# A change to a kernel

A Trainium2 kernel in raw Bass for eight cores. Each change is traced through the code before it is run; then its result is given, and at the end why.

## The inputs

From the reference program:

~~~python
kernel_name = 'mk_seq_postln_d1_jaxref_1024_ce3937'
def setup_inputs(seed: int = 0):
    np.random.seed(seed)
    _w = jnp.asarray
    def _L0_attn_setup():
        import jax, jax.numpy as jnp
        import numpy as np
        HEADS = 16
        NUM_CHUNKS = 8
        key = jax.random.key(seed)
        ks = jax.random.split(key, 6)
        B, T, C = (4, 4096, 1024)
        s = 1.0 / np.sqrt(C)
        x = jax.random.normal(ks[0], (B, T, C), jnp.float32)
        Wqkv = jax.random.normal(ks[1], (3 * C, C), jnp.float32) * s
        Wout = jax.random.normal(ks[2], (C, C), jnp.float32) * s
        bout = jnp.zeros((C,), jnp.float32)
        Wl1 = jax.random.normal(ks[3], (64, 1), jnp.float32)
        bl1 = jnp.zeros((64,), jnp.float32)
        Wl2 = jax.random.normal(ks[4], (HEADS, 64), jnp.float32) * 0.125
        bl2 = jnp.zeros((HEADS,), jnp.float32)
        return dict(x=x, Wqkv=Wqkv, Wout=Wout, bout=bout, Wl1=Wl1, bl1=bl1, Wl2=Wl2, bl2=bl2)
    _L0_attn_in = _L0_attn_setup()
    def _L0_ffn_setup():
        import jax, jax.numpy as jnp
        import numpy as np
        E = 8
        key = jax.random.key(seed)
        k0, k1, k2, k3 = jax.random.split(key, 4)
        B, S, H, F = (4, 4096, 1024, 4096)
        x = jax.random.normal(k0, (B, S, H), jnp.float32)
        Wr = jax.random.normal(k1, (E, H), jnp.float32) * 0.02
        W1 = jax.random.normal(k2, (E, H, F), jnp.float32) * 0.02
        b1 = jnp.zeros((E, F), jnp.float32)
        W2 = jax.random.normal(k3, (E, F, H), jnp.float32) * 0.02
        b2 = jnp.zeros((E, H), jnp.float32)
        return {'x': x, 'Wr': Wr, 'W1': W1, 'b1': b1, 'W2': W2, 'b2': b2}
    _L0_ffn_in = _L0_ffn_setup()
    _d = {
        "L0_attn_x": _L0_attn_in["x"],
        "L0_attn_Wqkv": _L0_attn_in["Wqkv"],
        "L0_attn_Wout": _L0_attn_in["Wout"],
        "L0_attn_bout": _L0_attn_in["bout"],
        "L0_attn_Wl1": _L0_attn_in["Wl1"],
        "L0_attn_bl1": _L0_attn_in["bl1"],
        "L0_attn_Wl2": _L0_attn_in["Wl2"],
        "L0_attn_bl2": _L0_attn_in["bl2"],
        "L0_ffn_Wr": _L0_ffn_in["Wr"],
        "L0_ffn_W1": _L0_ffn_in["W1"],
        "L0_ffn_b1": _L0_ffn_in["b1"],
        "L0_ffn_W2": _L0_ffn_in["W2"],
        "L0_ffn_b2": _L0_ffn_in["b2"],
    }
    _x0 = _d["L0_attn_x"]
    _d["L0_attn_x"] = jax.random.normal(jax.random.fold_in(jax.random.key(seed), 1), (8, 2048, 1024), dtype=_x0.dtype)
    del _x0
    return _d
~~~

## The kernel

This version passes the check below. Parts that the changes do not touch are left out, as marked.

~~~python
import numpy as np
import ml_dtypes
import concourse.bass as bass
import concourse.mybir as mybir
from concourse.bass_utils import run_bass_kernel_spmd
F32 = mybir.dt.float32
BF16 = mybir.dt.bfloat16
I32 = mybir.dt.int32
AF = mybir.ActivationFunctionType
ALU = mybir.AluOpType
AX = mybir.AxisListType
T = 2048
C = 1024
H = 16
FF = 4096
NE = 8
EPS = 1e-5
MAGIC = 0x5F1FFFF9
K1 = 0.703952253
K2 = 2.38924456
NP = 32
NU = 64
NT = 16
HS = 70
SEM_NAMES = (
    "cst", "lc", "c_id", "bout_in", "b2_in", "pos", "iota", "logpos", "h1", "small",
    "lam_mm", "lam", "lamb_mm", "lamb",
    "tr_mm", "tr_out", "b6_mm", "b6_out", "b7_mm", "b7_out", "sc_mm", "av_mm", "av_out",
    "mx", "ex", "rc", "psc", "xb", "bn", "mv", "lnv", "rs", "nw", "nrm", "nrmb",
    "h_mm", "gelu", "y_mm", "z2", "rt_mm", "rt_sb", "rtt_mm", "rsm", "rex", "p7", "nmr",
    "x1id", "xb2", "bn2", "mv2", "lnv2", "rs2", "nrm2",
) + tuple(f"wq{j}" for j in range(8)) + tuple(f"wk{j}" for j in range(8)) \
  + tuple(f"wv{n}" for n in range(4)) + tuple(f"wo{n}" for n in range(4)) \
  + tuple(f"xt{b}{n}" for b in range(2) for n in range(4)) \
  + tuple(f"lam_st{i}" for i in range(4)) + tuple(f"lam_in{i}" for i in range(4)) \
  + tuple(f"xr_in{i}" for i in range(6)) + tuple(f"z_st{i}" for i in range(6)) \
  + tuple(f"w1img{i}" for i in range(4)) + tuple(f"w2img{i}" for i in range(8)) \
  + tuple(f"w1_in{i}" for i in range(4)) + tuple(f"w2_in{i}" for i in range(8)) \
  + tuple(f"x1_in{i}" for i in range(2)) + tuple(f"out{i}" for i in range(4))
WO_HS = [23 + 2 * w for w in range(16)] + [57, 59, 61, 63, 64, 65, 66, 67]
WO_BY_HS = {i: w for w, i in enumerate(WO_HS)}
# ... lines 42 to 45 left out
SLOT = [(t + 2) % 6 for t in range(NT)]
TURN = [SLOT[:t].count(SLOT[t]) for t in range(NT)]
def x_chunk_at(i):
    s, r = divmod(i - 2, 16)
    return (s + 1, r // 2) if 1 <= s <= 2 and r in (0, 2, 4, 6) else None
TR_USERS = []
B6_USERS = []
B7_USERS = []
for i in range(HS):
    g, odd = divmod(i, 2)
    if i >= 6:
        TR_USERS.append(("t", i - 6))
    if not odd:
        if g < NP:
            B6_USERS.append(("q", g))
            B7_USERS.append(("k", g))
    else:
        if g == 0:
            B6_USERS.append(("v", 0))
        if g + 1 < NP:
            B6_USERS.append(("v", g + 1))
    if i in WO_BY_HS:
        B7_USERS.append(("wo", WO_BY_HS[i]))
    if i in X1_BY_HS:
        TR_USERS.append(("x1", X1_BY_HS[i]))
B7_USERS += [("wo", w) for w in range(24, 32)]
TR_USERS += [("x1", t) for t in range(11, 16)]
TR_AT = {b: n + 1 for n, b in enumerate(TR_USERS)}
B6_AT = {b: n + 1 for n, b in enumerate(B6_USERS)}
B7_AT = {b: n + 1 for n, b in enumerate(B7_USERS)}
def build_nc():
    nc = bass.Bass("TRN2", target_bir_lowering=False, dynamic_dma_scratch_size=16384)
    x_d = nc.dram_tensor("x", [T, C], F32, kind="ExternalInput")
    xt_d = nc.dram_tensor("xt", [4, 128, 4096], F32, kind="ExternalInput")
    wqk_d = nc.dram_tensor("wqk", [16, 128, 1024], F32, kind="ExternalInput")
    wv_d = nc.dram_tensor("wv", [4, 128, 2048], F32, kind="ExternalInput")
    wo_d = nc.dram_tensor("wo", [4, 128, 2048], F32, kind="ExternalInput")
    bout_d = nc.dram_tensor("bout", [C], F32, kind="ExternalInput")
    cst_d = nc.dram_tensor("cst", [128, 160], F32, kind="ExternalInput")
    lc_d = nc.dram_tensor("lc", [128, 344], F32, kind="ExternalInput")
    w1_d = nc.dram_tensor("w1", [C, FF], F32, kind="ExternalInput")
    w2_d = nc.dram_tensor("w2", [FF, C], F32, kind="ExternalInput")
    b2_d = nc.dram_tensor("b2", [C], F32, kind="ExternalInput")
    out_d = nc.dram_tensor("out", [T, C], F32, kind="ExternalOutput")
    w1img_d = nc.dram_tensor("w1img", [128, 32768], BF16, kind="Internal")
    w2img_d = nc.dram_tensor("w2img", [128, 32768], BF16, kind="Internal")
    lam_d = nc.dram_tensor("lamd", [H, T], F32, kind="Internal")
    z1_d = nc.dram_tensor("z1d", [T, C], F32, kind="Internal")
    ident_bf_d = nc.inline_tensor(np.eye(128, dtype=ml_dtypes.bfloat16), name="cidbf")
    A = nc.alloc_sbuf_tensor
    at = nc.alloc_sbuf_tensor_at
    identbf = A("identbf", [128, 128], BF16)
    cst = A("cst_sb", [128, 160], F32)
    wrT = A("wrT", [128, 64], BF16)
    mv = A("mv", [128, 32], F32)
    rstd = A("rstd", [128, 16], F32)
# ... lines 102 to 120 left out
    a_x1T = nc.lookup_mloc(x1T).addr
# ... lines 122 to 124 left out
    a_w2 = nc.lookup_mloc(w2sb).addr
    w1r = at("w1r", [128, 24576], BF16, offset=a_wq)
    xT = at("xT", [128, 8192], BF16, offset=a_h)
    qT = at("qT", [128, 2048], BF16, offset=a_h + 16384)
    kT = at("kT", [128, 2048], BF16, offset=a_h + 20480)
    vtok = at("vtok", [128, 4096], BF16, offset=a_h + 24576)
    pex = at("pex", [128, 4096], BF16, offset=a_w2)
    pts = at("pts", [128, 2048], BF16, offset=a_w2 + 8192)
    lams = at("lams", [128, 2048], F32, offset=a_w2 + 12288)
    x1bf = at("x1bf", [128, 2048], BF16, offset=a_w2 + 28672)
    woT = at("woT", [128, 8192], BF16, offset=a_w2 + 32768)
    aoT = at("aoT", [128, 8192], BF16, offset=a_w2 + 49152)
    xring = at("xring", [128, 4096], F32, offset=a_w1f)
    h1 = at("h1", [64, 2048], F32, offset=a_x1T)
    lamrow = at("lamrow", [16, 2048], F32, offset=a_x1T + 8192)
    iota = at("iota_sb", [64, 512], F32, offset=a_x1T + 16384)
    lc = at("lc_sb", [128, 344], F32, offset=a_x1T + 18432)
    wl1col, bl1col, bl2col, bl2rep = lc[0:64, 272:273], lc[0:64, 273:274], lc[0:16, 274:275], lc[:, 275:277]
    identf = cst[:, 32:160]
    sc_ps = nc.alloc_psum_tensor("sc_ps", [128, 2048], F32)
    tr_ps = nc.alloc_psum_tensor("tr_ps", [128, 1024], BF16)
    av_ps = nc.alloc_psum_tensor("av_ps", [128, 512], F32)
    b6_ps = nc.alloc_psum_tensor("b6_ps", [128, 512], F32)
    b7_ps = nc.alloc_psum_tensor("b7_ps", [128, 512], F32)
    y_ps = (tr_ps[:, :].bitcast(F32), av_ps[:, :], b6_ps[:, :], b7_ps[:, :])
    sem = {s: nc.alloc_semaphore(name=s) for s in SEM_NAMES}
    def ap(t, row, np_, p0, c0, *dims):
        return bass.AP(t, p0 * row + c0, [[row, np_], *[list(d) for d in dims]])
    def xa(t, jh=None):
        buf, o = (xring, SLOT[t] * 1024) if SLOT[t] < 4 else (xres, (SLOT[t] - 4) * 1024)
        if jh is None:
            return buf[:, o:o + 1024]
        return buf[:, o + jh * 512:o + jh * 512 + 512]
    def xf(t, jh=None):
        o = (t % 2) * 1024
        if jh is None:
            return xres[:, o:o + 1024]
        return xres[:, o + jh * 512:o + jh * 512 + 512]
    def rows(d, t):
        return bass.AP(d, t * 128 * 1024, [[1024, 128], [1, 1024]])
    def w1_at(f, cc):
        fb, f8 = divmod(f, 8)
        if fb == 3:
            return w1f[:, cc * 1024 + f8 * 128:cc * 1024 + f8 * 128 + 128]
        o = fb * 8192 + cc * 1024 + f8 * 128
        return w1r[:, o:o + 128]
    W2_PLACE = (0, 1, 2, 4, 5, 6, 7, 3)
    def w2_at(f, jh):
        o = W2_PLACE[f // 4] * 4096 + (f % 4) * 1024 + jh * 512
        return w2sb[:, o:o + 512]
    def sync_program(e):
        e.dma_start(cst[:, :], cst_d.ap()).then_inc(sem["cst"], 16)
        e.dma_start(identbf[:, :], ident_bf_d.ap()).then_inc(sem["c_id"], 16)
        for s in range(4):
            e.wait_ge(sem["lam"], s + 1)
            e.dma_start(bass.AP(lam_d, s * 512, [[T, 16], [1, 512]]),
                        ap(lamrow, 2048, 16, 0, s * 512, (1, 512))).then_inc(sem[f"lam_st{s}"], 16)
            if s == 0:
                e.wait_ge(sem["lam_st0"], 16)
                lam_load(e, 2)
                lam_load(e, 3)
        e.dma_start(bbc[:, :], bass.AP(bout_d, 0, [[0, 128], [1, 1024]])).then_inc(sem["bout_in"], 16)
        for s in range(1, 4):
            e.wait_ge(sem[f"lam_st{s}"], 16)
        for step in range(36):
            if step + 4 < NP:
                e.wait_ge(sem["b7_out"], B7_AT[("k", step)])
                lam_load(e, step + 4)
            if 5 <= step < 11:
                xa_load(e, step - 5)
            if step in Z1_STEP:
                z1_store(e, Z1_STEP[step])
            if step - 3 in Z1_STEP and Z1_STEP[step - 3] + 6 < NT:
                xa_load(e, Z1_STEP[step - 3] + 6)
            if step == 31:
                e.wait_ge(sem["b6_mm"], B6_AT[("v", 31)])
                e.wait_ge(sem["b7_mm"], B7_AT[("k", 31)])
                for fb in range(3):
                    e.wait_ge(sem[f"w1img{fb}"], 128)
                    e.dma_start(w1r[:, fb * 8192:fb * 8192 + 8192],
                                bass.AP(w1img_d, fb * 8192, [[32768, 128], [1, 8192]])).then_inc(sem[f"w1_in{fb}"], 16)
        for t in range(11, 14):
            z1_store(e, t)
# ... lines 208 to 210 left out
        e.wait_ge(sem["w1img3"], 128)
        e.dma_start(w1f[:, :], bass.AP(w1img_d, 3 * 8192, [[32768, 128], [1, 8192]])).then_inc(sem["w1_in3"], 16)
        z1_store(e, 14)
        e.wait_ge(sem["b7_mm"], B7_AT[("wo", 31)])
        for n in range(3, 7):
            w2_load(e, n)
        z1_store(e, 15)
        e.wait_ge(sem["xb"], 16)
        e.dma_start(bbc[:, :], bass.AP(b2_d, 0, [[0, 128], [1, 1024]])).then_inc(sem["b2_in"], 16)
        e.wait_ge(sem["tr_mm"], TR_AT[("x1", 15)])
        w2_load(e, 7)
# ... lines 222 to 231 left out
                e.wait_ge(sem[f"out{2 * (t % 2)}"], 16 * (t // 2 + 1))
                e.wait_ge(sem[f"out{2 * (t % 2) + 1}"], 16 * (t // 2 + 1))
                e.dma_start(xf(t), rows(z1_d, t + 2)).then_inc(sem[f"x1_in{t % 2}"], 16)
        for n in range(4):
            e.wait_ge(sem[f"out{n}"], 128)
        e.nop()
    def lam_load(e, g):
        s, p = divmod(g, 8)
        for hh in range(2):
            e.dma_start(ap(lams, 2048, 64, 64 * hh, (g % 4) * 512, (1, 512)),
                        bass.AP(lam_d, (2 * p + hh) * T + s * 512, [[0, 64], [1, 512]])).then_inc(sem[f"lam_in{g % 4}"], 16)
    def z1_store(e, t):
        e.wait_ge(sem["b7_out"], B7_AT[("wo", 2 * t + 1)])
        e.dma_start(rows(z1_d, t), xa(t)).then_inc(sem[f"z_st{SLOT[t]}"], 16)
    def xa_load(e, t):
        if t >= 6:
            e.wait_ge(sem["nrm"], t - 5)
            e.wait_ge(sem[f"z_st{SLOT[t]}"], 16 * TURN[t])
        e.dma_start(xa(t), rows(x_d, t)).then_inc(sem[f"xr_in{SLOT[t]}"], 16)
    def w2_load(e, n):
        e.wait_ge(sem[f"w2img{n}"], 64)
        e.dma_start(w2sb[:, W2_PLACE[n] * 4096:W2_PLACE[n] * 4096 + 4096],
                    bass.AP(w2img_d, n * 4096, [[32768, 128], [1, 4096]])).then_inc(sem[f"w2_in{n}"], 16)
    def xt_load(e, s, n):
        o = (s % 2) * 4096 + n * 1024
        e.dma_start(xT[:, o:o + 1024], bass.AP(xt_d, s * 128 * 4096 + n * 1024, [[4096, 128], [1, 1024]])).then_inc(
            sem[f"xt{s % 2}{n}"], 16)
    def wq_load(e, j):
        e.dma_start(wqkvT[:, j * 1024:j * 1024 + 1024], bass.AP(wqk_d, j * 128 * 1024, [[1024, 128], [1, 1024]])).then_inc(
            sem[f"wq{j}"], 16)
    def wk_load(e, j):
        e.dma_start(wqkvT[:, (8 + j) * 1024:(8 + j) * 1024 + 1024],
                    bass.AP(wqk_d, (8 + j) * 128 * 1024, [[1024, 128], [1, 1024]])).then_inc(sem[f"wk{j}"], 16)
    def wv_load(e, n):
        e.dma_start(wqkvT[:, 16384 + n * 2048:16384 + n * 2048 + 2048],
                    bass.AP(wv_d, n * 128 * 2048, [[2048, 128], [1, 2048]])).then_inc(sem[f"wv{n}"], 16)
    def wo_load(e, n):
        e.dma_start(woT[:, n * 2048:n * 2048 + 2048],
                    bass.AP(wo_d, n * 128 * 2048, [[2048, 128], [1, 2048]])).then_inc(sem[f"wo{n}"], 16)
    def gpsimd_program(e):
        wq_load(e, 0)
        e.iota(iota[:, :], [[1, 512]], base=0, channel_multiplier=0,
               allow_small_or_imprecise_dtypes=True).then_inc(sem["iota"], 1)
        for n in range(4):
            xt_load(e, 0, n)
# ... lines 277 to 293 left out
        for i in range(HS):
            g, odd = divmod(i, 2)
            u = i - 4
            if x_chunk_at(i) is not None:
                s, n = x_chunk_at(i)
                if n == 0:
                    e.wait_ge(sem["b6_mm"], B6_AT[("q", 8 * (s - 2) + 7)])
                    e.wait_ge(sem["b7_mm"], B7_AT[("k", 8 * (s - 2) + 7)])
                xt_load(e, s, n)
            if i in LN1_BY_HS:
                nmr_1(e, LN1_BY_HS[i])
            if 10 <= i < 62:
                image_dma(e, i - 10)
            if 0 <= u < NU:
                e.wait_ge(sem["rc"], u + 1)
                for j in range(4):
                    q = pex[:, (u % 4) * 1024 + j * 256:(u % 4) * 1024 + j * 256 + 256]
                    k = e.tensor_scalar(q, q, rr[:, (u % 2) * 4 + j:(u % 2) * 4 + j + 1], 1.0, ALU.mult, ALU.mult)
                k.then_inc(sem["psc"], 1)
            if i >= 17 and i % 4 == 1:
                add_bout(e, (i - 17) // 4)
        for t in range(14, 16):
            add_bout(e, t)
        e.wait_ge(sem["b7_out"], B7_AT[("k", 31)])
        e.wait_ge(sem["tr_mm"], TR_AT[("t", 63)])
        e.wait_ge(sem["av_mm"], 64)
        for f in range(12):
            e.dma_start(w2sb[:, f * 1024:f * 1024 + 1024],
                        bass.AP(w2_d, f * 128 * C, [[C, 128], [1, 1024]])).then_inc(sem[f"w2_in{f // 4}"], 16)
        for t in range(12, 16):
            nmr_1(e, t)
    def nmr_1(e, t):
        if t < 12:
            e.wait_ge(sem["rs"], t + 1)
        else:
            e.wait_ge(sem["nw"], 9 * (t - 11))
        e.tensor_scalar(nmr[:, t:t + 1], mv[:, 2 * t:2 * t + 1], rstd[:, t:t + 1], -1.0, ALU.mult, ALU.mult).then_inc(sem["nmr"], 1)
    def image_dma(e, n):
        if n < 32:
            fb, cc = divmod(n, 8)
            e.dma_start(bass.AP(w1img_d, fb * 8192 + cc * 1024, [[32768, 128], [1, 1024]]),
                        bass.AP(w1_d, cc * 128 * FF + fb * 1024, [[FF, 128], [1, 1024]])).then_inc(sem[f"w1img{fb}"], 16)
        else:
            f = n - 20
            e.dma_start(bass.AP(w2img_d, f * 1024, [[32768, 128], [1, 1024]]),
                        bass.AP(w2_d, f * 128 * C, [[C, 128], [1, 1024]])).then_inc(sem[f"w2img{f // 4}"], 16)
    def add_bout(e, t):
        if t == 0:
            e.wait_ge(sem["bout_in"], 16)
        e.wait_ge(sem[f"xr_in{SLOT[t]}"], 16 * (TURN[t] + 1))
        e.tensor_tensor(xa(t), xa(t), bbc[:, :], ALU.add).then_inc(sem["xb"], 1)
    def tensor_program(e):
        def mm(out, lhsT, rhs, start, stop):
            return e.matmul(out, lhsT, rhs, start=start, stop=stop, skip_group_check=True)
        def tr_bank(unit):
            if TR_AT[unit] > 1:
                e.wait_ge(sem["tr_out"], TR_AT[unit] - 1)
        def b6_bank(unit):
            if B6_AT[unit] > 1:
                e.wait_ge(sem["b6_out"], B6_AT[unit] - 1)
        def b7_bank(unit):
            if B7_AT[unit] > 1:
                e.wait_ge(sem["b7_out"], B7_AT[unit] - 1)
        def eight(dst, src):
            for cc in range(8):
                i = e.transpose(dst[:, cc * 128:cc * 128 + 128], src(cc), identbf[:, :])
            return i
        def x1_transpose(t):
            tr_bank(("x1", t))
            if t < 12:
                e.wait_ge(sem["nrm"], t + 1)
            else:
                e.wait_ge(sem["nrmb"], t - 11)
            o = (t % 2) * 1024
            eight(tr_ps, lambda cc: x1bf[:, o + cc * 128:o + cc * 128 + 128]).then_inc(sem["tr_mm"], 1)
        def xt_ready(s, n):
            e.wait_ge(sem[f"xt{s % 2}{n}"], 16 * (s // 2 + 1))
        def xT_at(s, cc, c0, n):
            o = (s % 2) * 4096 + cc * 512 + c0
            return xT[:, o:o + n]
        def q_unit(g):
            s, p = divmod(g, 8)
            b6_bank(("q", g))
            if s == 0:
                e.wait_ge(sem[f"wq{p}"], 16)
            for cc in range(8):
                if p == 0 and cc % 2 == 0:
                    xt_ready(s, cc // 2)
                i = mm(b6_ps[:, :], wqkvT[:, p * 1024 + cc * 128:p * 1024 + cc * 128 + 128], xT_at(s, cc, 0, 512), cc == 0, cc == 7)
            i.then_inc(sem["b6_mm"], 1)
        def k_unit(g):
            s, p = divmod(g, 8)
            b7_bank(("k", g))
            if s == 0:
                e.wait_ge(sem[f"wk{p}"], 16)
            for cc in range(8):
                o = (8 + p) * 1024 + cc * 128
                i = mm(b7_ps[:, :], wqkvT[:, o:o + 128], xT_at(s, cc, 0, 512), cc == 0, cc == 7)
            i.then_inc(sem["b7_mm"], 1)
        def v_unit(m):
            s, r = divmod(m, 8)
# ... lines 395 to 414 left out
        def wo_unit(w):
            s, r = divmod(w, 8)
            tt, jh = divmod(r, 2)
            b7_bank(("wo", w))
            if r == 0:
                e.wait_ge(sem["av_out"], 16 * s + 16)
            for cc in range(8):
                if w < 2 and cc % 4 == 0:
                    e.wait_ge(sem[f"wo{2 * jh + cc // 4}"], 16)
                o = (s % 2) * 4096 + cc * 512 + tt * 128
                i = mm(b7_ps[:, :], aoT[:, o:o + 128], woT[:, jh * 4096 + cc * 512:jh * 4096 + cc * 512 + 512], cc == 0, cc == 7)
            i.then_inc(sem["b7_mm"], 1)
        def score_unit(u):
            g, c = divmod(u, 2)
            e.wait_ge(sem["b6_out"], B6_AT[("q", g)])
            e.wait_ge(sem["b7_out"], B7_AT[("k", g)])
            if u >= 2:
                e.wait_ge(sem["ex"], u - 1)
            else:
                e.wait_ge(sem["lam"], 4)
            o = (g % 4) * 512 + c * 256
            for qb in range(2):
                for hh in range(2):
                    i = mm(sc_ps[:, (u % 2) * 1024 + hh * 512 + qb * 256:(u % 2) * 1024 + hh * 512 + qb * 256 + 256],
                           ap(qT, 2048, 64, 64 * hh, o + qb * 128, (1, 128)),
                           ap(kT, 2048, 64, 64 * hh, o, (1, 256)), True, True)
            i.then_inc(sem["sc_mm"], 1)
        def p_transpose(u):
            tr_bank(("t", u))
            e.wait_ge(sem["psc"], u + 1)
            if u == 0:
                e.wait_ge(sem["c_id"], 16)
            for hh in range(2):
                for kb in range(2):
                    for qb in range(2):
                        o = (u % 4) * 1024 + (hh * 2 + qb) * 256 + kb * 128
                        d = (hh * 2 + kb) * 256 + qb * 128
                        i = e.transpose(tr_ps[:, d:d + 128], pex[:, o:o + 128], identbf[:, :])
            i.then_inc(sem["tr_mm"], 1)
        def av_unit(u):
# ... lines 455 to 457 left out
            if u:
                e.wait_ge(sem["av_out"], u)
            e.wait_ge(sem["b6_out"], B6_AT[("v", 4 * n + 2 * c + 1 if n else 2 * (g // 2) + c)])
            for kb in range(2):
                for hh in range(2):
# ... lines 463 to 482 left out
        def y_unit(gi, tt, jh):
# ... lines 484 to 488 left out
            for f in range(32):
                if n < 2 and f % 4 == 0:
                    e.wait_ge(sem[f"w2_in{f // 4}"], 64 if f < 12 else 16)
                if tt == 0 and jh == 0:
                    e.wait_ge(sem["gelu"], 32 * gi + f + 1)
# ... lines 494 to 497 left out
        def router_scores():
            e.wait_ge(sem["tr_out"], TR_AT[("x1", 15)])
            e.wait_ge(sem["b7_out"], B7_AT[("wo", 31)])
            e.wait_ge(sem["small"], 1)
            for cc in range(8):
                for s in range(4):
                    i = mm(ap(b7_ps, 512, 8, 32 * s, 0, (1, 512)), wrT[:, cc * 8:cc * 8 + 8],
                           x1T[:, s * 4096 + cc * 512:s * 4096 + cc * 512 + 512], cc == 0, cc == 7)
            i.then_inc(sem["rt_mm"], 1)
        def router_back():
            e.wait_ge(sem["rt_sb"], 1)
            e.wait_ge(sem["cst"], 16)
            for tt in range(4):
                i = e.transpose(b6_ps[:, tt * 128:tt * 128 + 128], lsc[:, tt * 128:tt * 128 + 128], identf)
            i.then_inc(sem["rtt_mm"], 1)
        def lam_unit(s):
            e.wait_ge(sem["h1"], s + 1)
            if s >= 2:
                e.wait_ge(sem["lamb"], s - 1)
            i = mm(ap(sc_ps, 2048, 16, 0, s * 512, (1, 512)), lc[0:64, 0:16], h1[:, s * 512:s * 512 + 512], True, True)
            i.then_inc(sem["lam_mm"], 1)
        def lam_rows(p):
            mm(sc_ps[:, (2 + p) * 512:(2 + p) * 512 + 512], lc[0:64, 16 + p * 128:16 + p * 128 + 128], h1[:, 0:512], True, True).then_inc(
                sem["lamb_mm"], 1)
        e.wait_ge(sem["lc"], 16)
        e.wait_ge(sem["h1"], 1)
        lam_rows(0)
        lam_rows(1)
        lam_unit(0)
        for i in range(HS):
            g, odd = divmod(i, 2)
            u = i - 4
            if 0 <= u < NU:
                score_unit(u)
            if not odd and g < NP:
                q_unit(g)
            if odd:
                if g == 0:
                    v_unit(0)
                if g + 1 < NP:
                    v_unit(g + 1)
            if 0 <= u - 2 < NU:
                p_transpose(u - 2)
            if not odd:
                if g == 0:
                    lam_unit(1)
                if g < NP:
                    k_unit(g)
                if g == 0:
                    lam_unit(2)
                    lam_unit(3)
            if i in WO_BY_HS:
                wo_unit(WO_BY_HS[i])
            if 0 <= u - 2 < NU:
                av_unit(u - 2)
            if i in X1_BY_HS:
                x1_transpose(X1_BY_HS[i])
# ... lines 555 to 576 left out
    def scalar_program(e):
        e.dma_start(lc[:, :], lc_d.ap()).then_inc(sem["lc"], 16)
        e.wait_ge(sem["pos"], 2)
        e.wait_ge(sem["iota"], 1)
        e.activation(h1[:, 0:512], iota[:, :], AF.Ln, bias=posb[0:64, 0:1], scale=1.0).then_inc(sem["logpos"], 1)
        e.wait_ge(sem["lc"], 16)
        e.wait_ge(sem["logpos"], 1)
        e.activation(h1[:, 0:512], h1[:, 0:512], AF.Relu, bias=bl1col, scale=wl1col).then_inc(sem["h1"], 1)
        for s in range(1, 4):
            e.activation(h1[:, s * 512:s * 512 + 512], iota[:, :], AF.Ln, bias=posb[0:64, s:s + 1], scale=1.0).then_inc(sem["logpos"], 1)
        e.wait_ge(sem["logpos"], 4)
        for s in range(1, 4):
            e.activation(h1[:, s * 512:s * 512 + 512], h1[:, s * 512:s * 512 + 512], AF.Relu,
                         bias=bl1col, scale=wl1col).then_inc(sem["h1"], 1)
        for p in range(2):
            e.wait_ge(sem["lamb_mm"], p + 1)
            e.activation(lams[:, p * 512:p * 512 + 512], sc_ps[:, (2 + p) * 512:(2 + p) * 512 + 512], AF.Sigmoid,
                         bias=bl2rep[:, p:p + 1], scale=1.0).then_inc(sem["lamb"], 1)
        for s in range(4):
            e.wait_ge(sem["lam_mm"], s + 1)
            e.activation(lamrow[:, s * 512:s * 512 + 512], ap(sc_ps, 2048, 16, 0, s * 512, (1, 512)), AF.Sigmoid,
                         bias=bl2col, scale=1.0).then_inc(sem["lam"], 1)
            if s == 0:
                q_out(e, 0)
        for i in range(HS):
            g, odd = divmod(i, 2)
            u = i - 4
            if i in LN1_BY_HS:
                rstd_rows(e, LN1_BY_HS[i])
            if 0 <= u < NU:
                e.wait_ge(sem["mx"], u + 1)
                if u >= 4:
                    e.wait_ge(sem["tr_mm"], TR_AT[("t", u - 4)])
                if u >= 2:
                    e.wait_ge(sem["rc"], u - 1)
                exp_part(e, u, 0)
# ... lines 613 to 647 left out
    def rstd_rows(e, t):
        e.wait_ge(sem["mv"], t + 1)
        e.activation(lnt[:, 2:3], mv[:, 2 * t + 1:2 * t + 2], AF.Ln, bias=posb[:, 4:5], scale=1.0).then_inc(sem["lnv"], 1)
        e.wait_ge(sem["lnv"], t + 1)
        e.activation(rstd[:, t:t + 1], lnt[:, 2:3], AF.Exp, scale=-0.5).then_inc(sem["rs"], 1)
    def ln1_act(e, t):
        e.wait_ge(sem["nmr"], t + 1)
        if t >= 2:
            e.wait_ge(sem["tr_mm"], TR_AT[("x1", t - 2)])
        e.activation(x1bf[:, (t % 2) * 1024:(t % 2) * 1024 + 1024], xa(t), AF.Identity, bias=nmr[:, t:t + 1],
                     scale=rstd[:, t:t + 1]).then_inc(sem["nrm"], 1)
    def rstd_out(e, t):
        e.wait_ge(sem["mv2"], t + 1)
        e.activation(lnt[:, 2:3], mv2[:, (t % 2) * 2 + 1:(t % 2) * 2 + 2], AF.Ln, bias=posb[:, 4:5], scale=1.0).then_inc(sem["lnv2"], 1)
        e.wait_ge(sem["lnv2"], t - 11)
        e.activation(rs2[:, t % 2:t % 2 + 1], lnt[:, 2:3], AF.Exp, scale=-0.5).then_inc(sem["rs2"], 1)
    def gelu(e, n):
        gi, f = divmod(n, 32)
        e.wait_ge(sem["h_mm"], n + 1)
        if gi and f == 0:
            e.wait_ge(sem["y_mm"], 8 * gi)
        if n == 0:
            e.wait_ge(sem["sc_mm"], 64)
            e.wait_ge(sem["cst"], 16)
        if n == 24:
            e.wait_ge(sem["av_mm"], 64)
        e.activation(hT[:, f * 512:f * 512 + 512], sc_ps[:, (n % 4) * 512:(n % 4) * 512 + 512], AF.Gelu,
                     bias=cst[:, f:f + 1], scale=1.0).then_inc(sem["gelu"], 1)
    def exp_part(e, u, j):
        b = (u % 2) * 4 + j
        return e.activation(pex[:, (u % 4) * 1024 + j * 256:(u % 4) * 1024 + j * 256 + 256],
                            sc_ps[:, (u % 2) * 1024 + j * 256:(u % 2) * 1024 + j * 256 + 256], AF.Exp,
                            bias=nm[:, b:b + 1], scale=1.0, accum_out=sm[:, b:b + 1])
    def q_out(e, g):
        e.wait_ge(sem["b6_mm"], B6_AT[("q", g)])
        if g >= 4:
            e.wait_ge(sem["sc_mm"], 2 * (g - 4) + 2)
        e.mul(qT[:, (g % 4) * 512:(g % 4) * 512 + 512], b6_ps[:, :], 0.125).then_inc(sem["b6_out"], 1)
    def v_out(e, m):
        n, tt = divmod(m, 4)
        e.wait_ge(sem["b6_mm"], B6_AT[("v", m)])
        if n >= 2 and tt == 0:
            e.wait_ge(sem["av_mm"], 8 * (n - 2) + 8)
        if m < 4:
            a, half = divmod(m, 2)
            e.copy(ap(vtok, 4096, 128, 0, half * 1024 + a * 256, (512, 2), (1, 256)),
                   ap(b6_ps, 512, 128, 0, 0, (256, 2), (1, 256))).then_inc(sem["b6_out"], 1)
        else:
            o = (n % 2) * 2048 + tt * 512
            e.copy(vtok[:, o:o + 512], b6_ps[:, :]).then_inc(sem["b6_out"], 1)
    def av_out(e, u):
        g, c = divmod(u, 2)
        s, p = divmod(g, 8)
        e.wait_ge(sem["av_mm"], u + 1)
        if s >= 2 and p == 0 and c == 0:
            e.wait_ge(sem["b7_mm"], B7_AT[("wo", 8 * (s - 2) + 7)])
        o = (s % 2) * 4096 + p * 512 + c * 256
        e.copy(aoT[:, o:o + 256], av_ps[:, 0:256]).then_inc(sem["av_out"], 1)
    def x1_rows(e, t):
        e.wait_ge(sem[f"x1_in{t % 2}"], 16 * (t // 2 + 1))
        e.activation(xf(t), xf(t), AF.Identity, bias=nmr[:, t:t + 1], scale=rstd[:, t:t + 1]).then_inc(sem["x1id"], 1)
    def vector_program(e):
        for s in range(4):
            k = e.memset(posb[:, s:s + 1], 512.0 * s + 1.0)
        k.then_inc(sem["pos"], 1)
        e.memset(posb[:, 4:5], EPS)
        e.memset(lsc[:, :], 0.0).then_inc(sem["pos"], 1)
        e.wait_ge(sem["lc"], 16)
        e.tensor_copy(wrT[:, :], lc[:, 280:344]).then_inc(sem["small"], 1)
        for i in range(HS):
            g, odd = divmod(i, 2)
            u = i - 4
            if 0 <= u < NU:
                e.wait_ge(sem["sc_mm"], u + 1)
                e.tensor_reduce(nm[:, (u % 2) * 4:(u % 2) * 4 + 4],
                                ap(sc_ps, 2048, 128, 0, (u % 2) * 1024, (256, 4), (1, 256)),
                                AX.X, ALU.max, negate=True).then_inc(sem["mx"], 1)
            if 0 <= u - 2 < NU:
                v = u - 2
                e.wait_ge(sem["tr_mm"], TR_AT[("t", v)])
                if v >= 2:
                    e.wait_ge(sem["av_mm"], v - 1)
                e.tensor_copy(pts[:, (v % 2) * 1024:(v % 2) * 1024 + 1024], tr_ps[:, :]).then_inc(sem["tr_out"], 1)
            if not odd:
                if g < NP:
                    k_out(e, g)
            if i in WO_BY_HS:
                z1_half(e, WO_BY_HS[i])
            if 0 <= u < NU:
                e.wait_ge(sem["ex"], u + 1)
                if u >= 2:
                    e.wait_ge(sem["psc"], u - 1)
                e.reciprocal(rr[:, (u % 2) * 4:(u % 2) * 4 + 4], sm[:, (u % 2) * 4:(u % 2) * 4 + 4]).then_inc(sem["rc"], 1)
# ... lines 741 to 753 left out
        x1_out(e, 15)
        router_out(e)
        for t in range(NT):
            ln2_tile(e, t)
    def eight_of(t):
        return t[:, :].rearrange("p (a b) -> p a b", a=8)
    def k_out(e, g):
        e.wait_ge(sem["b7_mm"], B7_AT[("k", g)])
        if g < 2:
            e.wait_ge(sem["lamb"], g + 1)
        else:
            e.wait_ge(sem[f"lam_in{g % 4}"], 32 * (g // 4 + (1 if g % 4 >= 2 else 0)))
        if g >= 4:
            e.wait_ge(sem["sc_mm"], 2 * (g - 4) + 2)
        e.tensor_tensor(kT[:, (g % 4) * 512:(g % 4) * 512 + 512], b7_ps[:, :], lams[:, (g % 4) * 512:(g % 4) * 512 + 512],
                        ALU.mult).then_inc(sem["b7_out"], 1)
    def z1_half(e, w):
        t, jh = divmod(w, 2)
        e.wait_ge(sem["b7_mm"], B7_AT[("wo", w)])
        e.wait_ge(sem["xb"], t + 1)
        e.tensor_tensor(xa(t, jh), b7_ps[:, :], xa(t, jh), ALU.add).then_inc(sem["b7_out"], 1)
    def z1_stats(e, w):
        t, jh = divmod(w, 2)
        e.wait_ge(sem["b7_out"], B7_AT[("wo", w)])
        if t:
            e.wait_ge(sem["mv"], t)
        e.bn_stats(bns[:, jh * 6:jh * 6 + 6], xa(t, jh)).then_inc(sem["bn"], 1)
        if jh:
            e.wait_ge(sem["bn"], w + 1)
            e.bn_aggr(mv[:, 2 * t:2 * t + 2], bns[:, 0:12]).then_inc(sem["mv"], 1)
# ... lines 784 to 797 left out
    def ln1_rows(e, t):
        e.wait_ge(sem["mv"], t + 1)
        rsqrt(e, 9 * (t - 12), mv[:, 2 * t + 1:2 * t + 2], rstd[:, t:t + 1])
        e.wait_ge(sem["nw"], 9 * (t - 12) + 9)
        e.wait_ge(sem["tr_mm"], TR_AT[("x1", t - 2)])
        e.tensor_scalar(x1bf[:, (t % 2) * 1024:(t % 2) * 1024 + 1024], xa(t), mv[:, 2 * t:2 * t + 1], rstd[:, t:t + 1],
                        ALU.subtract, ALU.mult).then_inc(sem["nrmb"], 1)
    def x1_out(e, t):
        s, tt = divmod(t, 4)
        e.wait_ge(sem["tr_mm"], TR_AT[("x1", t)])
        e.tensor_copy(ap(x1T, 16384, 128, 0, s * 4096 + tt * 128, (512, 8), (1, 128)), eight_of(tr_ps)).then_inc(sem["tr_out"], 1)
    def router_out(e):
        e.wait_ge(sem["rt_mm"], 1)
        e.tensor_copy(lsc[:, :], b7_ps[:, :]).then_inc(sem["rt_sb"], 1)
        e.wait_ge(sem["rtt_mm"], 1)
        logits = ap(b6_ps, 512, 128, 0, 0, (128, 4), (32, 4), (1, 8))
# ... lines 814 to 816 left out
        e.wait_ge(sem["rsm"], 1)
        e.tensor_tensor(ex, logits, ap(rst, 48, 128, 0, 0, (4, 4), (1, 4), (0, 8)), ALU.subtract).then_inc(sem["rsm"], 1)
        e.wait_ge(sem["rex"], 1)
        e.tensor_reduce(s, ex, AX.X, ALU.add).then_inc(sem["rsm"], 1)
        e.wait_ge(sem["rsm"], 3)
        e.reciprocal(r, s).then_inc(sem["rsm"], 1)
        e.wait_ge(sem["rsm"], 4)
        e.tensor_tensor(p7[:, :], r, ap(lsc, 512, 128, 0, 7, (8, 16)), ALU.mult).then_inc(sem["p7"], 1)
    def ln2_tile(e, t):
        gi, tt = divmod(t, 4)
        p = p7[:, tt * 4 + gi:tt * 4 + gi + 1]
        if t == 0:
            e.wait_ge(sem["b2_in"], 16)
            e.wait_ge(sem["p7"], 1)
        e.wait_ge(sem["x1id"], t + 1)
        e.scalar_tensor_tensor(xf(t), bbc[:, :], p, xf(t), ALU.mult, ALU.add).then_inc(sem["xb2"], 1)
        e.wait_ge(sem["xb2"], t + 1)
        for jh in range(2):
            e.wait_ge(sem["y_mm"], 2 * t + jh + 1)
            e.scalar_tensor_tensor(xf(t, jh), y_ps[(2 * t + jh) % 4], p, xf(t, jh), ALU.mult, ALU.add).then_inc(sem["z2"], 1)
            e.wait_ge(sem["z2"], 2 * t + jh + 1)
            if t:
                e.wait_ge(sem["mv2"], t)
            e.bn_stats(bns[:, 12 + jh * 6:18 + jh * 6], xf(t, jh)).then_inc(sem["bn2"], 1)
        m = mv2[:, (t % 2) * 2:(t % 2) * 2 + 2]
        r = rs2[:, t % 2:t % 2 + 1]
        e.wait_ge(sem["bn2"], 2 * t + 2)
        e.bn_aggr(m, bns[:, 12:24]).then_inc(sem["mv2"], 1)
        e.wait_ge(sem["mv2"], t + 1)
        if t < 12:
            rsqrt(e, 36 + 9 * t, m[:, 1:2], r)
            e.wait_ge(sem["nw"], 36 + 9 * t + 9)
        else:
            e.wait_ge(sem["rs2"], t - 11)
        for jh in range(2):
            e.tensor_scalar(xf(t, jh), xf(t, jh), m[:, 0:1], r, ALU.subtract, ALU.mult).then_inc(sem["nrm2"], 1)
    with nc.Block() as block, nc.allow_low_precision(
            reason="bf16 matmul operands by design; fp32 accumulation stays in PSUM"):
        @block.tensor
        def _(eng):
            tensor_program(eng)
        @block.vector
        def _(eng):
            vector_program(eng)
        @block.scalar
        def _(eng):
            scalar_program(eng)
        @block.gpsimd
        def _(eng):
            gpsimd_program(eng)
        @block.sync
        def _(eng):
            sync_program(eng)
    return nc
_NC_CACHE = None
def kernel(L0_attn_x, L0_attn_Wqkv, L0_attn_Wout, L0_attn_bout, L0_attn_Wl1,
# ... lines 873 to 876 left out
    wqkv = np.asarray(L0_attn_Wqkv, np.float32)
    wout = np.asarray(L0_attn_Wout, np.float32)
    wr = np.asarray(L0_ffn_Wr, np.float32)
    bl2 = np.asarray(L0_attn_bl2, np.float32)
    wl2 = np.asarray(L0_attn_Wl2, np.float32)
    cst = np.concatenate([np.asarray(L0_ffn_b1, np.float32)[NE - 1].reshape(32, 128).T,
                          np.eye(128, dtype=np.float32)], axis=1)
    lc = np.zeros((128, 344), np.float32)
    lc[0:64, 0:16] = wl2.T
    lc[0:64, 16:272] = np.repeat(wl2[0:4], 64, axis=0).T
    lc[0:64, 272] = np.asarray(L0_attn_Wl1, np.float32)[:, 0]
    lc[0:64, 273] = np.asarray(L0_attn_bl1, np.float32)
    lc[0:16, 274] = bl2
    lc[:, 275:277] = np.repeat(bl2[0:4].reshape(2, 2), 64, axis=1).T
    lc[:, 280:344] = wr.reshape(NE, 8, 128).transpose(2, 1, 0).reshape(128, 64)
    common = {
        "wqk": np.ascontiguousarray(wqkv[:2 * C].reshape(16, 128, 8, 128).transpose(0, 3, 2, 1).reshape(16, 128, 1024)),
        "wv": np.ascontiguousarray(np.concatenate([
            wqkv[2 * C:2 * C + 512].reshape(2, 256, 8, 128).transpose(0, 3, 2, 1).reshape(2, 128, 2048),
            wqkv[2 * C + 512:].reshape(512, 2, 4, 128).transpose(1, 3, 2, 0).reshape(2, 128, 2048)], axis=0)),
        "wo": np.ascontiguousarray(wout.reshape(2, 512, 2, 4, 128).transpose(0, 2, 4, 3, 1).reshape(4, 128, 2048)),
        "bout": np.ascontiguousarray(np.asarray(L0_attn_bout, np.float32)),
        "cst": np.ascontiguousarray(cst),
# ... lines 900 to 912 left out
~~~

## The check

Each version is built for the chip and then run in the instruction-level simulator with its race detector on. The run must end, and the outputs must be finite and agree with the reference within bounds. A version can fail by a data race, a semaphore race, a deadlock, NaN or inf, wrong values, a read of memory that it has not written, or a refusal by the build. The simulator fills memory that was never written with NaN and refuses most reads of bytes that still belong to an earlier tile.

## Change 1, to the kernel above

~~~diff
--- before.py
+++ after.py
@@ -24,7 +24,7 @@
 HS = 70
 SEM_NAMES = (
     "cst", "lc", "c_id", "bout_in", "b2_in", "pos", "iota", "logpos", "h1", "small",
-    "lam_mm", "lam", "lamb_mm", "lamb",
+    "lam_mm", "lam", "lam0", "lsplit", "c_sel",
     "tr_mm", "tr_out", "b6_mm", "b6_out", "b7_mm", "b7_out", "sc_mm", "av_mm", "av_out",
     "mx", "ex", "rc", "psc", "xb", "bn", "mv", "lnv", "rs", "nw", "nrm", "nrmb",
     "h_mm", "gelu", "y_mm", "z2", "rt_mm", "rt_sb", "rtt_mm", "rsm", "rex", "p7", "nmr",
@@ -32,7 +32,7 @@
 ) + tuple(f"wq{j}" for j in range(8)) + tuple(f"wk{j}" for j in range(8)) \
   + tuple(f"wv{n}" for n in range(4)) + tuple(f"wo{n}" for n in range(4)) \
   + tuple(f"xt{b}{n}" for b in range(2) for n in range(4)) \
-  + tuple(f"lam_st{i}" for i in range(4)) + tuple(f"lam_in{i}" for i in range(4)) \
+  + tuple(f"lam_in{i}" for i in range(4)) \
   + tuple(f"xr_in{i}" for i in range(6)) + tuple(f"z_st{i}" for i in range(6)) \
   + tuple(f"w1img{i}" for i in range(4)) + tuple(f"w2img{i}" for i in range(8)) \
   + tuple(f"w1_in{i}" for i in range(4)) + tuple(f"w2_in{i}" for i in range(8)) \
@@ -58,7 +58,7 @@
     if not odd:
         if g < NP:
             B6_USERS.append(("q", g))
-            B7_USERS.append(("k", g))
+            B7_USERS += [("l", g), ("k", g)]
     else:
         if g == 0:
             B6_USERS.append(("v", 0))
@@ -82,15 +82,18 @@
     wo_d = nc.dram_tensor("wo", [4, 128, 2048], F32, kind="ExternalInput")
     bout_d = nc.dram_tensor("bout", [C], F32, kind="ExternalInput")
     cst_d = nc.dram_tensor("cst", [128, 160], F32, kind="ExternalInput")
-    lc_d = nc.dram_tensor("lc", [128, 344], F32, kind="ExternalInput")
+    lc_d = nc.dram_tensor("lc", [128, 88], F32, kind="ExternalInput")
     w1_d = nc.dram_tensor("w1", [C, FF], F32, kind="ExternalInput")
     w2_d = nc.dram_tensor("w2", [FF, C], F32, kind="ExternalInput")
     b2_d = nc.dram_tensor("b2", [C], F32, kind="ExternalInput")
     out_d = nc.dram_tensor("out", [T, C], F32, kind="ExternalOutput")
     w1img_d = nc.dram_tensor("w1img", [128, 32768], BF16, kind="Internal")
     w2img_d = nc.dram_tensor("w2img", [128, 32768], BF16, kind="Internal")
-    lam_d = nc.dram_tensor("lamd", [H, T], F32, kind="Internal")
     z1_d = nc.dram_tensor("z1d", [T, C], F32, kind="Internal")
+    sel_np = np.zeros((64, 8, 2, 64), dtype=ml_dtypes.bfloat16)
+    for j in range(48):
+        sel_np[j, (j % 16) // 2, j % 2, :] = 1.0
+    sel_d = nc.inline_tensor(sel_np.reshape(64, 1024), name="csel")
     ident_bf_d = nc.inline_tensor(np.eye(128, dtype=ml_dtypes.bfloat16), name="cidbf")
     A = nc.alloc_sbuf_tensor
     at = nc.alloc_sbuf_tensor_at
@@ -130,7 +133,9 @@
     vtok = at("vtok", [128, 4096], BF16, offset=a_h + 24576)
     pex = at("pex", [128, 4096], BF16, offset=a_w2)
     pts = at("pts", [128, 2048], BF16, offset=a_w2 + 8192)
-    lams = at("lams", [128, 2048], F32, offset=a_w2 + 12288)
+    lams = at("lams", [128, 1024], F32, offset=a_w2 + 12288)
+    lamq = at("lamq", [64, 2048], BF16, offset=a_w2 + 20480)
+    sel = at("sel", [64, 1024], BF16, offset=a_w2 + 24576)
     x1bf = at("x1bf", [128, 2048], BF16, offset=a_w2 + 28672)
     woT = at("woT", [128, 8192], BF16, offset=a_w2 + 32768)
     aoT = at("aoT", [128, 8192], BF16, offset=a_w2 + 49152)
@@ -138,8 +143,11 @@
     h1 = at("h1", [64, 2048], F32, offset=a_x1T)
     lamrow = at("lamrow", [16, 2048], F32, offset=a_x1T + 8192)
     iota = at("iota_sb", [64, 512], F32, offset=a_x1T + 16384)
-    lc = at("lc_sb", [128, 344], F32, offset=a_x1T + 18432)
-    wl1col, bl1col, bl2col, bl2rep = lc[0:64, 272:273], lc[0:64, 273:274], lc[0:16, 274:275], lc[:, 275:277]
+    lc = at("lc_sb", [128, 88], F32, offset=a_x1T + 18432)
+    lhi = at("lhi", [16, 2048], BF16, offset=a_x1T + 20480)
+    lmid = at("lmid", [16, 2048], BF16, offset=a_x1T + 24576)
+    llo = at("llo", [16, 2048], BF16, offset=a_x1T + 28672)
+    wl1col, bl1col, bl2col = lc[0:64, 16:17], lc[0:64, 17:18], lc[0:16, 18:19]
     identf = cst[:, 32:160]
     sc_ps = nc.alloc_psum_tensor("sc_ps", [128, 2048], F32)
     tr_ps = nc.alloc_psum_tensor("tr_ps", [128, 1024], BF16)
@@ -175,22 +183,17 @@
     def sync_program(e):
         e.dma_start(cst[:, :], cst_d.ap()).then_inc(sem["cst"], 16)
         e.dma_start(identbf[:, :], ident_bf_d.ap()).then_inc(sem["c_id"], 16)
+        e.dma_start(sel[:, :], sel_d.ap()).then_inc(sem["c_sel"], 16)
+        e.wait_ge(sem["lam0"], 1)
         for s in range(4):
-            e.wait_ge(sem["lam"], s + 1)
-            e.dma_start(bass.AP(lam_d, s * 512, [[T, 16], [1, 512]]),
-                        ap(lamrow, 2048, 16, 0, s * 512, (1, 512))).then_inc(sem[f"lam_st{s}"], 16)
-            if s == 0:
-                e.wait_ge(sem["lam_st0"], 16)
-                lam_load(e, 2)
-                lam_load(e, 3)
+            e.wait_ge(sem["lsplit"], 4 * s + 4)
+            for n, part in enumerate((lhi, lmid, llo)):
+                e.dma_start(ap(lamq, 2048, 16, 16 * n, s * 512, (1, 512)),
+                            ap(part, 2048, 16, 0, s * 512, (1, 512))).then_inc(sem[f"lam_in{s}"], 16)
         e.dma_start(bbc[:, :], bass.AP(bout_d, 0, [[0, 128], [1, 1024]])).then_inc(sem["bout_in"], 16)
-        for s in range(1, 4):
-            e.wait_ge(sem[f"lam_st{s}"], 16)
         for step in range(36):
-            if step + 4 < NP:
+            if 5 <= step < 11:
                 e.wait_ge(sem["b7_out"], B7_AT[("k", step)])
-                lam_load(e, step + 4)
-            if 5 <= step < 11:
                 xa_load(e, step - 5)
             if step in Z1_STEP:
                 z1_store(e, Z1_STEP[step])
@@ -235,11 +238,6 @@
         for n in range(4):
             e.wait_ge(sem[f"out{n}"], 128)
         e.nop()
-    def lam_load(e, g):
-        s, p = divmod(g, 8)
-        for hh in range(2):
-            e.dma_start(ap(lams, 2048, 64, 64 * hh, (g % 4) * 512, (1, 512)),
-                        bass.AP(lam_d, (2 * p + hh) * T + s * 512, [[0, 64], [1, 512]])).then_inc(sem[f"lam_in{g % 4}"], 16)
     def z1_store(e, t):
         e.wait_ge(sem["b7_out"], B7_AT[("wo", 2 * t + 1)])
         e.dma_start(rows(z1_d, t), xa(t)).then_inc(sem[f"z_st{SLOT[t]}"], 16)
@@ -302,8 +300,8 @@
                 xt_load(e, s, n)
             if i in LN1_BY_HS:
                 nmr_1(e, LN1_BY_HS[i])
-            if 10 <= i < 62:
-                image_dma(e, i - 10)
+            if 14 <= i < 66:
+                image_dma(e, i - 14)
             if 0 <= u < NU:
                 e.wait_ge(sem["rc"], u + 1)
                 for j in range(4):
@@ -512,23 +510,26 @@
             i.then_inc(sem["rtt_mm"], 1)
         def lam_unit(s):
             e.wait_ge(sem["h1"], s + 1)
-            if s >= 2:
-                e.wait_ge(sem["lamb"], s - 1)
             i = mm(ap(sc_ps, 2048, 16, 0, s * 512, (1, 512)), lc[0:64, 0:16], h1[:, s * 512:s * 512 + 512], True, True)
             i.then_inc(sem["lam_mm"], 1)
-        def lam_rows(p):
-            mm(sc_ps[:, (2 + p) * 512:(2 + p) * 512 + 512], lc[0:64, 16 + p * 128:16 + p * 128 + 128], h1[:, 0:512], True, True).then_inc(
-                sem["lamb_mm"], 1)
+        def lam_rows(g):
+            s, p = divmod(g, 8)
+            b7_bank(("l", g))
+            if g == 0:
+                e.wait_ge(sem["c_sel"], 16)
+            if p == 0:
+                e.wait_ge(sem[f"lam_in{s}"], 48)
+            mm(b7_ps[:, :], sel[:, p * 128:p * 128 + 128], lamq[:, s * 512:s * 512 + 512], True, True).then_inc(sem["b7_mm"], 1)
         e.wait_ge(sem["lc"], 16)
         e.wait_ge(sem["h1"], 1)
-        lam_rows(0)
-        lam_rows(1)
         lam_unit(0)
         for i in range(HS):
             g, odd = divmod(i, 2)
             u = i - 4
             if 0 <= u < NU:
                 score_unit(u)
+            if not odd and 0 < g < NP:
+                lam_rows(g)
             if not odd and g < NP:
                 q_unit(g)
             if odd:
@@ -541,11 +542,11 @@
             if not odd:
                 if g == 0:
                     lam_unit(1)
+                    lam_unit(2)
+                    lam_unit(3)
+                    lam_rows(0)
                 if g < NP:
                     k_unit(g)
-                if g == 0:
-                    lam_unit(2)
-                    lam_unit(3)
             if i in WO_BY_HS:
                 wo_unit(WO_BY_HS[i])
             if 0 <= u - 2 < NU:
@@ -588,21 +589,20 @@
         for s in range(1, 4):
             e.activation(h1[:, s * 512:s * 512 + 512], h1[:, s * 512:s * 512 + 512], AF.Relu,
                          bias=bl1col, scale=wl1col).then_inc(sem["h1"], 1)
-        for p in range(2):
-            e.wait_ge(sem["lamb_mm"], p + 1)
-            e.activation(lams[:, p * 512:p * 512 + 512], sc_ps[:, (2 + p) * 512:(2 + p) * 512 + 512], AF.Sigmoid,
-                         bias=bl2rep[:, p:p + 1], scale=1.0).then_inc(sem["lamb"], 1)
         for s in range(4):
             e.wait_ge(sem["lam_mm"], s + 1)
             e.activation(lamrow[:, s * 512:s * 512 + 512], ap(sc_ps, 2048, 16, 0, s * 512, (1, 512)), AF.Sigmoid,
                          bias=bl2col, scale=1.0).then_inc(sem["lam"], 1)
             if s == 0:
                 q_out(e, 0)
+        lam_out(e, 0)
         for i in range(HS):
             g, odd = divmod(i, 2)
             u = i - 4
             if i in LN1_BY_HS:
                 rstd_rows(e, LN1_BY_HS[i])
+            if not odd and 0 < g < NP:
+                lam_out(e, g)
             if 0 <= u < NU:
                 e.wait_ge(sem["mx"], u + 1)
                 if u >= 4:
@@ -678,6 +678,11 @@
         return e.activation(pex[:, (u % 4) * 1024 + j * 256:(u % 4) * 1024 + j * 256 + 256],
                             sc_ps[:, (u % 2) * 1024 + j * 256:(u % 2) * 1024 + j * 256 + 256], AF.Exp,
                             bias=nm[:, b:b + 1], scale=1.0, accum_out=sm[:, b:b + 1])
+    def lam_out(e, g):
+        e.wait_ge(sem["b7_mm"], B7_AT[("l", g)])
+        if g >= 2:
+            e.wait_ge(sem["b7_out"], B7_AT[("k", g - 2)])
+        e.copy(lams[:, (g % 2) * 512:(g % 2) * 512 + 512], b7_ps[:, :]).then_inc(sem["b7_out"], 1)
     def q_out(e, g):
         e.wait_ge(sem["b6_mm"], B6_AT[("q", g)])
         if g >= 4:
@@ -712,8 +717,10 @@
         k.then_inc(sem["pos"], 1)
         e.memset(posb[:, 4:5], EPS)
         e.memset(lsc[:, :], 0.0).then_inc(sem["pos"], 1)
+        e.memset(lamq[:, :], 0.0).then_inc(sem["lam0"], 1)
         e.wait_ge(sem["lc"], 16)
-        e.tensor_copy(wrT[:, :], lc[:, 280:344]).then_inc(sem["small"], 1)
+        e.tensor_copy(wrT[:, :], lc[:, 24:88]).then_inc(sem["small"], 1)
+        lam_split(e, 0)
         for i in range(HS):
             g, odd = divmod(i, 2)
             u = i - 4
@@ -731,6 +738,9 @@
             if not odd:
                 if g < NP:
                     k_out(e, g)
+                if g == 0:
+                    for s in range(1, 4):
+                        lam_split(e, s)
             if i in WO_BY_HS:
                 z1_half(e, WO_BY_HS[i])
             if 0 <= u < NU:
@@ -757,15 +767,23 @@
             ln2_tile(e, t)
     def eight_of(t):
         return t[:, :].rearrange("p (a b) -> p a b", a=8)
+    def lam_split(e, s):
+        o = s * 512
+        row, hi, mid, lo = (t[:, o:o + 512] for t in (lamrow, lhi, lmid, llo))
+        e.wait_ge(sem["lam"], s + 1)
+        e.tensor_copy(hi, row).then_inc(sem["lsplit"], 1)
+        e.wait_ge(sem["lsplit"], 4 * s + 1)
+        e.tensor_tensor(row, row, hi, ALU.subtract).then_inc(sem["lsplit"], 1)
+        e.wait_ge(sem["lsplit"], 4 * s + 2)
+        e.tensor_copy(mid, row).then_inc(sem["lsplit"], 1)
+        e.wait_ge(sem["lsplit"], 4 * s + 3)
+        e.tensor_tensor(lo, row, mid, ALU.subtract).then_inc(sem["lsplit"], 1)
     def k_out(e, g):
         e.wait_ge(sem["b7_mm"], B7_AT[("k", g)])
-        if g < 2:
-            e.wait_ge(sem["lamb"], g + 1)
-        else:
-            e.wait_ge(sem[f"lam_in{g % 4}"], 32 * (g // 4 + (1 if g % 4 >= 2 else 0)))
+        e.wait_ge(sem["b7_out"], B7_AT[("l", g)])
         if g >= 4:
             e.wait_ge(sem["sc_mm"], 2 * (g - 4) + 2)
-        e.tensor_tensor(kT[:, (g % 4) * 512:(g % 4) * 512 + 512], b7_ps[:, :], lams[:, (g % 4) * 512:(g % 4) * 512 + 512],
+        e.tensor_tensor(kT[:, (g % 4) * 512:(g % 4) * 512 + 512], b7_ps[:, :], lams[:, (g % 2) * 512:(g % 2) * 512 + 512],
                         ALU.mult).then_inc(sem["b7_out"], 1)
     def z1_half(e, w):
         t, jh = divmod(w, 2)
@@ -881,14 +899,12 @@
     wl2 = np.asarray(L0_attn_Wl2, np.float32)
     cst = np.concatenate([np.asarray(L0_ffn_b1, np.float32)[NE - 1].reshape(32, 128).T,
                           np.eye(128, dtype=np.float32)], axis=1)
-    lc = np.zeros((128, 344), np.float32)
+    lc = np.zeros((128, 88), np.float32)
     lc[0:64, 0:16] = wl2.T
-    lc[0:64, 16:272] = np.repeat(wl2[0:4], 64, axis=0).T
-    lc[0:64, 272] = np.asarray(L0_attn_Wl1, np.float32)[:, 0]
-    lc[0:64, 273] = np.asarray(L0_attn_bl1, np.float32)
-    lc[0:16, 274] = bl2
-    lc[:, 275:277] = np.repeat(bl2[0:4].reshape(2, 2), 64, axis=1).T
-    lc[:, 280:344] = wr.reshape(NE, 8, 128).transpose(2, 1, 0).reshape(128, 64)
+    lc[0:64, 16] = np.asarray(L0_attn_Wl1, np.float32)[:, 0]
+    lc[0:64, 17] = np.asarray(L0_attn_bl1, np.float32)
+    lc[0:16, 18] = bl2
+    lc[:, 24:88] = wr.reshape(NE, 8, 128).transpose(2, 1, 0).reshape(128, 64)
     common = {
         "wqk": np.ascontiguousarray(wqkv[:2 * C].reshape(16, 128, 8, 128).transpose(0, 3, 2, 1).reshape(16, 128, 1024)),
         "wv": np.ascontiguousarray(np.concatenate([
~~~

### Trace

1. The diff, in order.
- Semaphores: `lamb_mm`, `lamb` and `lam_st0..3` go; `lam0`, `lsplit` and `c_sel` come.
- `B7_USERS` gains `("l", g)` before `("k", g)`.
- `lc` shrinks from 344 to 88 columns; `lam_d` goes; inline `sel_d` [64,1024] comes.
- `lams` halves; `lamq` and `sel` enter the w2sb area; `lhi`, `lmid` and `llo` enter the x1T area.
- Sync: split rows go by DMA into `lamq`; `lam_load` and its pacing waits go.
- GpSimd: `image_dma` starts at i=14.
- PE: `lam_rows(g)` becomes a selection matmul into b7_ps for every g.
- Scalar: `lam_out` copies b7 to `lams`. Vector: memset of `lamq`, `lam_split`, new `k_out` waits.
- Host: `lc` repacked.

2. Layout under a_w2, in bytes. pex 0–8192, pts 8192–12288, lams 12288–16384 (1024 fp32), lamq 20480–24576, sel 24576–26624, x1bf from 28672. No overlap. Under a_x1T: h1 0–8192, lamrow 8192–16384, iota 16384–18432, lc 18432–18784, lhi 20480–24576, lmid to 28672, llo to 32768. Group s=3 of x1T ends at 16384 bf16, or 32768 bytes, so llo fits exactly.

3. Could a later tenant overwrite the new buffers too early? GpSimd loads `w2sb[:, f*1024...]` for f 0..11, bytes 0–24576, which covers lams and all of lamq. It waits for `b7_out` at ("k",31). That value follows lam_rows(31), the last lamq reader, and k_out(31), the last lams reader. `w2_load(e, 7)` has place 3, bytes 24576–32768, on top of sel; Sync has by then waited for `b7_mm` at ("wo",31), past the last read of sel.

4. x1T against lhi, lmid, llo. `x1_out(t)` writes group t//4: lhi lies in group 2 and the other two in group 3. Tile 8 needs wo units 16 and 17, at i=57 and 59. PE waits for `lam_in3` ≥ 48 at lam_rows(24), i=48, so all twelve DMA reads have landed by then, and x1_out(8) waits for a later PE transpose through `tr_mm`. The in-place lamrow writes are on Vector, which also writes group 1; the last `lsplit` value is awaited by Sync, then by PE through `lam_in3`. Group 1's first write is tile 4, after wo units 8 and 9 at i=39 and 41. Is lam_split(3) ordered before that? Its own last instruction is reached through `lsplit`, Sync, and `lam_in`; PE waits only lam_in0..2 by i=41. But lam_split's inner waits cover every lamrow write, and only its final subtract, reading lamrow, is not waited on by Vector itself. That is a read before a write on the same engine. Sync waited for `lsplit` 16 before issuing the bout DMA, which GpSimd awaits at add_bout(0), whose `xb` Vector awaits in z1_half(0) at i=23. That closes it.

5. lam_split by hand. s=0: copy hi makes 1; wait 1; subtract makes 2; wait 2; copy mid makes 3; wait 3; lo makes 4; Sync waits for 4. s=3: 13, 14, 15, 16, with waits 13, 14, 15 and Sync at 16. Each read-after-write has its wait. Both inputs start at partition 0, so quadrants agree, and all are in SBUF. The fp32 row is split into three bf16 parts, about 24 bits in all.

6. lamq fill. `e.memset(lamq[:, :], 0.0)` increments `lam0`; Sync waits for it before its DMAs. Three DMAs of 16 put partitions 0–15, 16–31 and 32–47 in place; `lam_in{s}` reaches 48, and PE waits for the whole 48. Partitions 48–63 are zero in lamq and in sel. sel column p*128+hh*64+x is one where j%16 equals 2p+hh, so output rows 64hh.. carry head 2p+hh, in hi+mid+lo. sel is awaited through `c_sel`. The output is 128×512 fp32, one bank, with start set; K=64 at partition 0.

7. b7 chain. Users begin l0=1, k0=2, l1=3, k1=4. `lam_rows(g)` waits for `b7_out` AT−1; `lam_out` waits for `b7_mm` at l and increments; `k_unit` waits for that; `k_out` waits for `b7_mm` at k. Scalar and Vector both increment `b7_out`: can two increments cross? Each passes through a PE wait and then `b7_mm` before the next, so they alternate strictly. With wo: at i=23 wo0 follows k11; at i=24 l12 precedes k12. PE issues in that same order (lam_rows, k_unit, wo_unit); even wo steps 64 and 66 have g ≥ 32, with no l or k. Scalar and Vector never read the bank together.

8. lams double buffering. lam_out(2) writes slot 0 after `b7_out` at k0, so k_out(0) has finished. k_out(g) waits for `b7_out` at l(g). Both directions are covered up to g=31.

9. Start-up deadlock? Scalar makes lam 1 from lam_unit(0); q_out(0) needs q_unit(0), issued before lam_unit(1). Scalar's remaining lam steps need lam_units 1–3, issued before lam_rows(0). lam_rows(0) needs lam_split(0), which needs only lam 1 and lc. Then lam_out(0), k_unit(0), k_out(0), lam_split(1..3), and Sync goes on. No cycle.

10. Steady-state deadlock at even i, say 24. lam_out(12) precedes Scalar's exp for u=20. PE's score_unit(20) needs ex 19, from step 22. lam_rows(12) needs z1_half(0) of step 23, placed before Vector's wait for ex of that step. k_out(12) comes before the reciprocal. q_unit(12) now sits behind z1_half(0); its Scalar reader may be in the partly left-out scalar loop, but z1_half needs wo_unit(0), which already preceded q_unit on PE, and `xb` from add_bout at i=17. No return edge is visible.

11. Removed waits. The old `lamb` waits guarded sc banks 2 and 3 against lam_rows, which no longer writes there; score_unit still waits for `lam` 4. Removed `lam_load` pacing at Sync: xa loads at steps 5–10 keep the k wait, later ones wait for `nrm` and `z_st`, and z1_store has its own wait.

12. image_dma. n runs 0..51 for i 14..65, within HS=70; w1img2 finishes at i=37, before Sync needs it. Host lc columns 16, 17, 18 and 24:88 match the slices wl1col, bl1col, bl2col and wrT.

13. Left-out lines of sync_program, gpsimd_program, scalar_program, vector_program, h_unit and y_unit cannot be checked for stale names or literal `b7_out` values; the printed ones use B7_AT.

14. Weighing: no fault found. The riskiest access is the gpsimd w2 load over lamq and lams, closed by `e.wait_ge(sem["b7_out"], B7_AT[("k", 31)])`. The b7 chain with two incrementing engines is the next risk and is serial through PE. The forecast is that the version passes.

Verdict before the run: it passes the check (chance of passing: 88 in 100).

### Result

The version passed the check. It also gave the right result on a Trainium2 chip.

## Why change 1 passed

A near version deadlocked:

~~~text
DeadlockException: Deadlock detected!
simulate(): machine quiescent with 5 timeline(s) still parked — deadlock:
  Core 0: ACT waits for PE, PE waits for ACT.
  Core 0: ACT is stuck at I-7034 (EventSemaphore, just before kernel.py:595): lam_mm (Sem110) is 2 and must be >= 3. PE I-100 (Matmult, kernel.py:345) would add 1, but comes 11 instructions after I-89, where PE is stuck; 1 more instruction would add to it.
  Core 0: PE is stuck at I-89 (EventSemaphore, just before kernel.py:345): b7_out (Sem120) is 0 and must be >= 1. ACT I-7039 (TensorCopy, kernel.py:686) would add 1, but comes 5 instructions after I-7034, where ACT is stuck; 95 more instructions would add to it.
[cut]
~~~

From that version to this one:

~~~diff
--- before.py
+++ after.py
@@ -543,10 +543,9 @@
                 if g == 0:
                     lam_unit(1)
+                    lam_unit(2)
+                    lam_unit(3)
                     lam_rows(0)
                 if g < NP:
                     k_unit(g)
-                if g == 0:
-                    lam_unit(2)
-                    lam_unit(3)
             if i in WO_BY_HS:
                 wo_unit(WO_BY_HS[i])
@@ -722,6 +721,5 @@
         e.wait_ge(sem["lc"], 16)
         e.tensor_copy(wrT[:, :], lc[:, 24:88]).then_inc(sem["small"], 1)
-        for s in range(4):
-            lam_split(e, s)
+        lam_split(e, 0)
         for i in range(HS):
             g, odd = divmod(i, 2)
@@ -741,4 +739,7 @@
                 if g < NP:
                     k_out(e, g)
+                if g == 0:
+                    for s in range(1, 4):
+                        lam_split(e, s)
             if i in WO_BY_HS:
                 z1_half(e, WO_BY_HS[i])
~~~

The place where it could most easily have broken is PE's order at i=0. Every lambda row now passes through b7_ps, so `k_unit(0)` needs `b7_out` ≥ 1: `("l", 0)` is user 1 and `("k", 0)` user 2. Only `lam_out(e, 0)` gives that count. On ACT it stands behind the whole `for s in range(4)` loop, which waits for `lam_mm` up to 4. `lam_unit(2)` and `lam_unit(3)` must therefore stand before `k_unit(0)` on PE, and here they stand before `lam_rows(0)`.

The near version issued them after `k_unit(g)`. Its message shows the cycle: `lam_mm` is 2, from units 0 and 1, and ACT needs 3; PE is stuck because `b7_out` is 0 and must be at least 1. ACT's TensorCopy, the copy in `lam_out`, comes 5 instructions after ACT's stuck wait, and PE's next `lam_mm` matmul comes 11 after PE's.

With the two units first, PE meets no wait on `b7_out` before them, so ACT reaches `lam_out(0)`. In the kernel before the change, `k_unit(0)` was the first b7 user and waited for no `b7_out`, so the old order was safe there. The deciding rule, that each of these queues meets its waits in program order, comes from the code and the message.

The trace in hindsight. Step 9 decided it: "Scalar's remaining lam steps need lam_units 1–3, issued before lam_rows(0)" is the order whose absence deadlocked the near version. Step 11 names only one use of the old `lamb` waits: those in `k_out` guarded its reads of `lams`, which its wait for `b7_out` at `("l", g)` now guards. The recounts hold, among them b7 users 1 to 4, `lsplit` 13 to 16, the w2sb load ending at byte 24576, and `image_dma` covering n 0 to 51. Step 10 leaned on the partly left-out scalar loop for q's reader, and step 13 left stale names in unseen lines open; the pass settles both for this version in the simulator, and the chip run gave the right result.

To carry over. When a change puts a new producer into a shared PSUM bank's chain, check at start-up that every matmul its evacuating engine waits for earlier in its own queue is issued by PE before PE's first wait on that evacuation.
